# A change to a kernel

A Trainium2 kernel in raw Bass. Each change is traced through the code before it is run; then its result is given, and at the end why.

## The inputs

From the reference program:

~~~python
kernel_name = 'mk_vit_tower_postln_d1_tok_img1024_r4_1ee1a2'
~~~

The reference program's inputs, by name, type and shape:

~~~text
x: float32 [64, 3, 96, 96]
L0_tok_W: float32 [256, 768]
L0_tok_b: float32 [256]
L0_tok_cls_token: float32 [1, 1, 256]
L0_tok_pos_enc: float32 [1, 37, 256]
L0_attn_W_in: float32 [1024, 256]
L0_attn_conv_w: float32 [512, 1, 4]
L0_attn_conv_b: float32 [512]
L0_attn_W_x: float32 [33, 512]
L0_attn_W_dt: float32 [512, 1]
L0_attn_b_dt: float32 [512]
L0_attn_A_log: float32 [512, 16]
L0_attn_D_param: float32 [512]
L0_attn_W_out: float32 [256, 512]
L0_ffn_gate_w: float32 [32, 256]
L0_ffn_expert_gate: float32 [32, 128, 256]
L0_ffn_expert_up: float32 [32, 128, 256]
L0_ffn_expert_down: float32 [32, 256, 128]
L0_ffn_shared_gate_w: float32 [128, 256]
L0_ffn_shared_up_w: float32 [128, 256]
L0_ffn_shared_down_w: float32 [256, 128]
~~~

## The kernel

This version passes the check below. Parts that the changes do not touch are left out, as marked.

~~~python
from contextlib import ExitStack
import concourse.bass as bass
from concourse import mybir
F32 = mybir.dt.float32
BF16 = mybir.dt.bfloat16
I32 = mybir.dt.int32
U32 = mybir.dt.uint32
ALU = mybir.AluOpType
ACT = mybir.ActivationFunctionType
AX = mybir.AxisListType
P = 128
IMAGES, CHANNELS, SIDE, PATCH = 64, 3, 96, 16
GRID = SIDE // PATCH
PATCHES = GRID * GRID
TOKENS = PATCHES + 1
ROWS_ALL = IMAGES * TOKENS
FEATS = CHANNELS * PATCH * PATCH
DM, DI, STATES, TAPS = 256, 512, 16, 4
EXPERTS, TOPK, GROUPS, TOPG, HID = 32, 8, 8, 4, 128
PER_GROUP = EXPERTS // GROUPS
TI = 6
TILES = -(-IMAGES // TI)
N = TI * TOKENS
HALF = N // 2
NP = TI * PATCHES
KF, KM, KI = FEATS // P, DM // P, DI // P
FIRST_IMAGES = IMAGES - (TILES - 1) * TI
ROWS = 2 * STATES
SPLIT = 3 * ROWS
SPLITS = 4
BLOCKS = (ROWS_ALL * TOPK + EXPERTS * (P - 1)) // P
ROW = DM + EXPERTS
EW = 3 * DM
ARENA = EXPERTS * EW
# ... lines 35 to 41 stand in the diff
SCATTERS = (0, 0, 1, 1, 1, 0, 1, 1, 2, 3, 2, 2, 1, 1, 0, 0)
SCATTERS_LAST = (0, 0, 2, 2, 1, 1, 1, 2, 2, 1, 2, 1, 1, 0, 0, 0)
MAGIC = float(2 ** 23)
AHEAD = XG - 3
AT_BASE, AT_ADD, AT_STATS, AT_SHIFT, AT_OUT, AT_SEND = -1, 5, 17, 23, 24, 28
LAST_ROWS = tuple((b, TOPK - 1 - j) for j in range(3) for b in range(2)) + tuple((b, k) for b in range(2) for k in (4, 3, 2, 1, 0))
LAST_HALF = 11
LOGITS = 2 * N
EPS = 1e-5
SMALL = 2.0 ** -11
def images(t):
    return FIRST_IMAGES if t == 0 else TI
def width(t):
    return TOKENS * images(t)
def half(t):
    return width(t) // 2
def row0(t):
    return 0 if t == 0 else FIRST_IMAGES * TOKENS + N * (t - 1)
def scatter_rows(t):
    return -(-half(t) // 16) * 16
def blocks_by(t):
    return ((row0(t) + width(t)) * TOPK + EXPERTS * (P - 1)) // P
def pieces_of(t):
    cut = half(t) // 16 * 16
    return (0, cut), (cut, half(t))
def token_rows(rows, t):
    return rows[row0(t):row0(t) + width(t), :].rearrange("(b p) d -> p b d", b=2)
def cut(buf, t, c=KI):
    return buf[:, 0:c * width(t)].rearrange("p (c n) -> p c n", c=c)
def build(nc, x, w_tok, b_tok, cls_tok, pos, w_in_x, w_in_z, conv_w, conv_b, w_x, w_dt, b_dt, a_log, d_par, w_out,
          gate_w, experts, shared, out, pool_rows, y_rows, bases):
    with ExitStack() as ctx:
# ... lines 74 to 77 left out
        def sem(name):
            return ctx.enter_context(nc.semaphore(name))
# ... lines 80 to 95 left out
        drive = [carve(KI * N) for _ in range(DRIVES)]
        state = [carve(KI * N) for _ in range(2)]
        read = [carve(KI * N) for _ in range(3)]
        b_row = [carve(N) for _ in range(B_ROWS)]
# ... lines 100 to 119 left out
        before = sb("before", [P, P])
# ... lines 121 to 133 left out
        delta, du = [delta_even, delta_odd], [du_even, du_odd]
# ... lines 135 to 205 left out
        BC = [ps("BC0"), ps("BC1")]
# ... lines 207 to 209 left out
        PX, PG, PH, PY = Y, BC, D, [F, K]
        def pair(bank, t):
            return bank[:, 0:2 * width(t)].rearrange("p (c n) -> p c n", c=2)
# ... lines 213 to 226 left out
        cleared = sem("cleared")
        posb_step = sem("posb_step")
        columns_done = sem("columns_done")
        aexp_done = sem("aexp_done")
        inw4_done = sem("inw4_done")
        mixer_setup = sem("mixer_setup")
        filled = sem("filled")
        tok_done = sem("tok_done")
        h0_done = sem("h0_done")
        conv_done = sem("conv_done")
        conv_tanh = sem("conv_tanh")
        x2_done = sem("x2_done")
        dt_done = sem("dt_done")
        rows_done = sem("rows_done")
        bc_split = sem("bc_split")
        dt_taken = sem("dt_taken")
        soft_exp = sem("soft_exp")
        small_done = sem("small_done")
        series_done = sem("series_done")
        product_done = sem("product_done")
        soft_ln = sem("soft_ln")
        soft_sum = sem("soft_sum")
        delta_done = sem("delta_done")
        du_done = sem("du_done")
        bc_done = sem("bc_done")
# ... lines 252 to 258 stand in the diff
        y_added = sem("y_added")
        z_done = sem("z_done")
        z_tanh = sem("z_tanh")
        z2_done = sem("z2_done")
        gated_done = sem("gated_done")
        mixed = sem("mixed")
        stats_done = sem("stats_done")
        mv_done = sem("mv_done")
        refine_step = sem("refine_step")
        rstd_done = sem("rstd_done")
        h1_done = sem("h1_done")
        h1t_done = sem("h1t_done")
        h1t_copied = sem("h1t_copied")
        logits_done = sem("logits_done")
        ex_taken = sem("ex_taken")
        ex_done = sem("ex_done")
        route_step = sem("route_step")
        route_gate = sem("route_gate")
        chosen_done = sem("chosen_done")
        winv_done = sem("winv_done")
        weights_done = sem("weights_done")
        shared_gu = sem("shared_gu")
        shared_tanh = sem("shared_tanh")
        shared_act = sem("shared_act")
        shared_hid = sem("shared_hid")
        shared_out = sem("shared_out")
# ... lines 285 to 312 left out
        hidt_done = sem("hidt_done")
        hidt_copied = sem("hidt_copied")
        down_done = sem("down_done")
        ys_done = sem("ys_done")
        written = [sem(f"written{q}") for q in range(YS)]
        base_in = [sem(f"base_in{q}") for q in range(TOT)]
        gathered = [sem(f"gathered{k}") for k in range(TOPK)]
        gathered_last = [sem(f"gathered_last{k}") for k in range(TOPK)]
        summed = sem("summed")
        ostats_done = sem("ostats_done")
        omv_done = sem("omv_done")
        oeps_done = sem("oeps_done")
        opow_done = sem("opow_done")
        oshift_done = sem("oshift_done")
        out_done = sem("out_done")
        out_sent = [sem(f"out_sent{q}") for q in range(TOT)]
        EMBED_LOADS = [(posb[:], pos), (tokb[:], b_tok), (clsb[:], cls_tok)]
        CONV_LOADS = [(inw_x, w_in_x), (convw, conv_w.broadcast_to([P, TAPS, DI])),
                      (bias, conv_b.broadcast_to([SPLIT, DI]))]
        MIXER_LOADS = [(inw_z[:], w_in_z), (alog[:], a_log), (xw_raw[:], w_x), (dpar[:], d_par), (dt_scale[:], w_dt),
                       (dt_bias[:], b_dt)]
        LATER_LOADS = [(outw[:], w_out), (gatew[:], gate_w), (sharedw[:], shared)]
        CLEARED = 10
        ROUTE = 12
        REFINE = 3
# ... lines 338 to 347 stand in the diff
            nc.gpsimd.tensor_scalar(var_eps[0:h], mv[0:h, :, 1], EPS, None, ALU.add).then_inc(step, 1)
            nc.gpsimd.tensor_scalar(shift[0:h], mv[0:h, :, 0], -1.0, None, ALU.mult).then_inc(step, 1)
            pool.wait_ge(step, done - 1)
            nc.gpsimd.tensor_tensor(rstd[0:h], var_eps[0:h], minus_half[0:h], ALU.pow).then_inc(step, 1)
            pool.wait_ge(step, done)
            nc.gpsimd.tensor_tensor(shift[0:h], shift[0:h], rstd[0:h], ALU.mult).then_inc(ready, 1)
        def rank_bank(t):
            return K if t < TILES - 1 else F
        def both(buf, h):
            return buf[0:h, None, :].broadcast_to([h, 2, EXPERTS])
        block = ctx.enter_context(nc.Block())
        @block.sync
        def _(sp):
            sp.dma_start(tokw, w_tok).then_inc(tokw_in, 16)
            sp.dma_start(cut_patches(patches, 0), x[0][:, :, 0:PATCHES * images(0)]).then_inc(patches_in, 16)
            for to, of in EMBED_LOADS:
                sp.dma_start(to, of).then_inc(embed_in, 16)
            for to, of in CONV_LOADS:
                sp.dma_start(to, of).then_inc(conv_in, 16)
            for to, of in MIXER_LOADS:
                sp.dma_start(to, of).then_inc(mixer_in, 16)
            for to, of in LATER_LOADS:
                sp.dma_start(to, of).then_inc(later_in, 16)
            def load_patches(n):
                sp.wait_ge(tok_done, KM * n)
# ... lines 373 to 381 left out
            for f in range(FILLS):
                lo, hi = f * whole, BLOCKS if f == FILLS - 1 else (f + 1) * whole
                sp.dma_start(pool_rows[lo * P:hi * P, :].rearrange("(b p) d -> p b d", p=P),
                             filler[:, None, :].broadcast_to([P, hi - lo, ROW])).then_inc(filled, 16)
# ... lines 386 to 391 left out
            sp.wait_ge(du_done, TILES)
# ... lines 393 to 437 left out
        def _(pool):
# ... lines 439 to 504 left out
                nc.gpsimd.tensor_tensor(slot1[0:h], slot1[0:h], chosen[0:h], ALU.mult).then_inc(slots_done, 1)
                assert done[0] == ALLOC * (t + 1)
                yield
            def close(t):
                done = [HOT * t]
                def in_turn(ins):
                    done[0] += 1
                    ins.then_inc(hot_step, 1)
                    pool.wait_ge(hot_step, done[0])
                end = ends[(t + 1) % 2]
                in_turn(nc.gpsimd.tensor_scalar(opened[:], fresh[:], 0.0, None, ALU.is_gt))
                in_turn(nc.gpsimd.tensor_tensor(opened[:], opened[:], off_diff[:], ALU.mult))
                in_turn(nc.gpsimd.tensor_tensor(old_off[:], old_off[:], opened[:], ALU.subtract))
                in_turn(nc.gpsimd.tensor_tensor(past[:], block_no[:], both(end, P), ALU.subtract))
                in_turn(nc.gpsimd.tensor_scalar(past[:], past[:], 0.0, None, ALU.is_ge))
                in_turn(nc.gpsimd.tensor_tensor(past_sum[:], past_sum[:], past[:], ALU.add))
            def rows_ready(t):
                if t == 0:
                    pool.wait_ge(filled, 16 * FILLS)
                pool.wait_ge(h1_done, t + 1)
                pool.wait_ge(weights_done, t + 1)
                pool.wait_ge(slot_ready, t + 1)
            def scatter(t, b, k, landed):
                q, r = t % 2, scatter_rows(t)
                nc.gpsimd.indirect_dma_start(
                    out=pool_rows, out_offset=bass.IndirectOffsetOnAxis(ap=slot_of[q][0:r, b, k:k + 1], axis=0),
# ... lines 531 to 543 stand in the diff
                pool.wait_ge(soft_sum, n + 1)
                nc.gpsimd.tensor_tensor(cut(small, n), cut(small, n), cut(series, n), ALU.mult).then_inc(product_done, 1)
            def refine_mixed(t):
                pool.wait_ge(mv_done, t + 1)
                if t > 0:
                    pool.wait_ge(h1_done, t)
                refine(pool, half(t), refine_step, REFINE * (t + 1), rstd_done)
            def pieces(i, s):
                t, n = i - 1, i + 1
                back, mix, front = i >= 1, 0 <= i < TILES, n < TILES
                first, second = ALLOCATE if front else ALLOCATE_LAST
                if back and mix and s == first:
                    allocating[0] = allocation(t)
                if back and mix and s in (first, second):
                    next(allocating[0])
                if i >= 2 and mix:
                    of = SCATTERS if front else SCATTERS_LAST
                    for at in range(sum(of[:s]), sum(of[:s + 1])):
                        if at == 0:
                            rows_ready(i - 2)
                        scatter(i - 2, at // TOPK, at % TOPK, scattered[i % 2])
                if back and front and s == 15:
                    close(t)
            allocating = [None]
            for i in range(-1, TILES):
                for s in range(STATES):
                    g = STATES * i + s
                    if i >= 1 and s == 5:
# ... lines 572 to 580 stand in the diff
                    pool.wait_ge(last_eps, 1)
                    nc.gpsimd.tensor_tensor(rstd[0:HALF], var_eps[0:HALF], minus_half[0:HALF], ALU.pow).then_inc(last_root, 1)
                scatter(TILES - 2, at // TOPK, at % TOPK, scattered[(TILES - 2) % 2])
            rows_ready(TILES - 1)
            for k in reversed(range(TOPK)):
                for b in range(2):
                    scatter(TILES - 1, b, k, scattered_last[k])
            def gather(t, k, b, landed):
                r = scatter_rows(t)
                nc.gpsimd.indirect_dma_start(
                    out=gat[0:r, k, b, :], out_offset=None, in_=y_rows[0:(blocks_by(t) - k) * P, :],
                    in_offset=bass.IndirectOffsetOnAxis(ap=slot_all[0:r, t, b, k:k + 1], axis=0)).then_inc(landed, 16)
            def root(n, h, b):
                pool.wait_ge(oeps_done, n + 1)
                nc.gpsimd.tensor_tensor(rstd[0:h, b], var_eps[0:h, b], minus_half[0:h, b], ALU.pow).then_inc(opow_done, 1)
            def blocks_written(t, k):
                n = blocks_by(t) - k
                for q in range(YS) if k == TOPK - 1 else [(n - 1) % YS]:
                    pool.wait_ge(written[q], 16 * ((n - 1 - q) // YS + 1))
            pool.wait_ge(all_slots, TILES)
            for t in range(TILES - 1):
                for j in range(TOPK):
                    k = TOPK - 1 - j
                    blocks_written(t, k)
                    if t > 0:
# ... lines 606 to 622 left out
        def _(pe):
# ... lines 624 to 634 left out
            def convolve(n, c, k):
# ... lines 636 to 641 left out
                w = width(n)
# ... lines 643 to 653 left out
            def project_dt(n):
# ... lines 655 to 657 left out
                w = width(n)
                for c in range(KI):
                    mm = nc.tensor.matmul(F[:, 0:w], dtw[:, c, :], cut(x2[n % 2], n)[:, c, :], start=(c == 0), stop=(c == KI - 1))
                mm.then_inc(dt_done, 1)
            def project_bc(n):
                if n > 1:
                    pe.wait_ge(base_done, n - 1)
                w = width(n)
                for c in range(KI):
                    mm = nc.tensor.matmul(K[0:SPLIT, N:N + w], xw[:, c].rearrange("p a b -> p (a b)"), cut(x2[n % 2], n)[:, c, :],
                                          start=(c == 0), stop=(c == KI - 1))
                mm.then_inc(rows_done, 1)
            def project_z(i, b):
                if b == 1:
                    pe.wait_ge(z2_done, 2 * i + 1)
                else:
                    if i > 0:
                        pe.wait_ge(rank_taken, i)
                    else:
                        pe.wait_ge(mixer_in, 16 * len(MIXER_LOADS))
                    if i + 1 < TILES:
                        pe.wait_ge(bc_split, SPLITS * (i + 1) + 2)
                w = width(i)
                for c in range(2):
                    for k in range(KM):
                        at = 2 * b + c
                        mm = nc.tensor.matmul(K[:, c * w:(c + 1) * w].rearrange("p (a t) -> p a t", t=TOKENS),
                                              inw_z[:, k, at * P:(at + 1) * P], h0[i % 3][:, k, 0:images(i), :],
                                              start=(k == 0), stop=(k == KM - 1))
                mm.then_inc(z_done, 1)
            def spread(g):
                if (g + 1) % STATES == 0 and g + 1 < STATES * TILES:
                    pe.wait_ge(bc_split, SPLITS * ((g + 1) // STATES + 1))
# ... lines 691 to 697 stand in the diff
                    if 0 <= state_ < STATES * TILES:
                        i, s = divmod(state_, STATES)
                        w = width(i)
                        mm = nc.tensor.matmul(BC[g % 2][:, j * N:j * N + w], sel[:, STATES * j + s, :], bc_rows[i % 2][:, 0:w],
                                              start=True, stop=True)
                mm.then_inc(bc_done, 1)
            def add_x(i):
                w = width(i)
                for c in range(KI):
                    mm = nc.tensor.matmul(Y[c // 2][:, (c % 2) * w:(c % 2 + 1) * w], diag_d[:, c, :], cut(x2[i % 2], i)[:, c, :],
                                          start=False, stop=False, skip_group_check=True)
                mm.then_inc(x_added, 1)
            def add_up(g):
                i, s = divmod(g, STATES)
                if s == 0 and i > 0:
                    pe.wait_ge(gated_done, 2 * i)
                pe.wait_ge(read_done, g + 1)
                w = 2 * width(i)
                for j in range(2):
                    mm = nc.tensor.matmul(Y[j][:, 0:w], ident[:], read[g % 3][:, j * w:(j + 1) * w], start=(s == 0),
                                          stop=(s == STATES - 1), skip_group_check=True)
                mm.then_inc(y_added, 1)
            def add_tokens(t):
                h, a = half(t), images(t) // 2
                pe.wait_ge(z2_done, 2 * t + 2)
# ... lines 723 to 727 left out
            def project_out(t, b):
# ... lines 729 to 734 left out
                for c in range(KI):
                    mm = nc.tensor.matmul(to, cut(gated, t)[:, c, b * h:(b + 1) * h], outw[:, c, :], start=False, stop=(c == KI - 1),
                                          skip_group_check=True)
                mm.then_inc(mixed, 1)
            def turn_h1(t):
                h, w = half(t), width(t)
# ... lines 741 to 746 left out
            def route(t):
                h = half(t)
                pe.wait_ge(h1t_copied, t + 1)
                for b in range(2):
                    for k in range(KM):
                        mm = nc.tensor.matmul(K[0:h, LOGITS + b * EXPERTS:LOGITS + (b + 1) * EXPERTS], cut(h1t, t, KM)[:, k, b * h:(b + 1) * h],
                                              gatew[:, k, :], start=(k == 0), stop=(k == KM - 1))
                mm.then_inc(logits_done, 1)
            def shared_gate_up(t):
                w = width(t)
                if t == TILES - 1:
                    pe.wait_ge(ex_done, t + 1)
                for g in range(2):
                    for k in range(KM):
                        mm = nc.tensor.matmul(K[:, g * w:(g + 1) * w], sharedw[:, k * DM + g * P:k * DM + (g + 1) * P],
                                              cut(h1t, t, KM)[:, k, :], start=(k == 0), stop=(k == KM - 1))
# ... lines 763 to 785 left out
            def pieces(i, s):
                t, n = i - 1, i + 1
                back, mix, front = i >= 1, 0 <= i < TILES, n < TILES
                if front and s == 0:
                    for k in range(KM):
                        convolve(n, 1, k)
                if i == TILES - 1 and s == 2:
                    add_x(i)
                if back and s == 0:
                    add_tokens(t)
                if back and s in (2, 3):
                    project_out(t, s - 2)
                if front and s in (4, 5):
                    convolve(n, 2, s - 4)
                if back and s == 6:
                    turn_h1(t)
                if back and s == 7:
                    route(t)
                    if mix:
                        shared_gate_up(t)
                if front and s in (7, 8):
                    convolve(n, 3, s - 7)
                if back and not mix and s == 8:
                    shared_gate_up(t)
                if back and mix and s == 9:
                    shared_down(t)
                if front and s == 10:
                    project_dt(n)
                if back and s == (10 if mix else 11):
                    rank_chosen(t)
                if front and s == 10:
                    project_bc(n)
                if mix and s in (12, 14):
                    project_z(i, (s - 12) // 2)
                if i + 2 < TILES:
                    if s in (11, 13):
                        project_patches(i + 2, (s - 11) // 2)
                    if s in (14, 15):
                        convolve(i + 2, 0, s - 14)
                if 0 <= i < TILES - 1 and s == 13:
                    add_x(i)
# ... lines 827 to 831 left out
            for i in range(-1, TILES + 1):
                for s in range(STATES):
# ... lines 834 to 836 left out
                    pieces(i, s)
# ... lines 838 to 889 left out
        def _(act):
            act.wait_ge(pick_step, 2)
            nc.scalar.activation(sel[:], pick[:, :, None].broadcast_to([SPLIT, ROWS, P]), ACT.Copy).then_inc(sel_done, 1)
# ... lines 893 to 896 left out
            def tanh_conv(n, b):
# ... lines 898 to 901 left out
                nc.scalar.activation(cut(half_tanh, n)[:, 2 * b:2 * b + 2, :], pair(F, n), ACT.Tanh, scale=0.5).then_inc(conv_tanh, 1)
            def tanh_gate(i, b):
# ... lines 904 to 906 left out
                nc.scalar.activation(cut(tanh_z, i)[:, 2 * b:2 * b + 2, :], pair(K, i), ACT.Tanh, scale=0.5).then_inc(z_tanh, 1)
            def take_dt(n, c):
                if c == 0:
                    act.wait_ge(dt_done, n + 1)
                    if n > 0:
                        act.wait_ge(du_done, n)
                nc.scalar.activation(cut(soft, n)[:, c, :], F[:, 0:width(n)], ACT.Abs, scale=dt_scale[:, c:c + 1], bias=dt_bias[:, c:c + 1])
                last = nc.scalar.activation(cut(delta[n % 2], n)[:, c, :], F[:, 0:width(n)], ACT.Relu, scale=dt_scale[:, c:c + 1],
                                            bias=dt_bias[:, c:c + 1])
                if c == KI - 1:
                    last.then_inc(dt_taken, 1)
            def split(n, part):
                w, at, rows = width(n), SPLITS * n, bc_rows[n % 2]
                if part == 0:
                    act.wait_ge(rows_done, n + 1)
                    if n > 1:
                        act.wait_ge(bc_done, STATES * (n - 1) + 1)
                    nc.scalar.activation(rows[:, 0:w], K[0:SPLIT, N:N + w], ACT.Copy).then_inc(bc_split, 1)
                    return
                act.wait_ge(bc_split, at + 2)
                nc.scalar.activation(mid[:, 0:w], rest[:, 0:w], ACT.Copy)
                nc.scalar.activation(rows[ROWS:2 * ROWS, 0:w], rest[ROWS:2 * ROWS, 0:w], ACT.Copy).then_inc(bc_split, 1)
            def softplus_exp(n):
                act.wait_ge(dt_taken, n + 1)
                nc.scalar.activation(cut(soft, n), cut(soft, n), ACT.Exp, scale=-1.0).then_inc(soft_exp, 1)
            def softplus_series(n):
                act.wait_ge(small_done, n + 1)
                nc.scalar.activation(cut(series, n), cut(small, n), ACT.Identity, scale=-0.5, bias=one_col[:]).then_inc(series_done, 1)
            def softplus_ln(n):
                act.wait_ge(soft_exp, n + 1)
                nc.scalar.activation(cut(half_tanh, n), cut(soft, n), ACT.Ln, bias=one_col[:]).then_inc(soft_ln, 1)
# ... lines 938 to 946 stand in the diff
                    act.wait_ge(scan_done, 2 * (g - 1) + b + 1)
                elif b == 0:
                    act.wait_ge(mixer_setup, 1)
                if s == 0 and b == 0:
                    act.wait_ge(delta_done, i + 1)
                w = width(i)
                for c in range(2):
                    last = nc.scalar.activation(
                        D[b][:, c * w:(c + 1) * w].rearrange("p (a t) -> p a t", t=TOKENS)[:, :, 1:TOKENS],
                        cut(delta[i % 2], i)[:, 2 * b + c, :].rearrange("p (a t) -> p a t", t=TOKENS)[:, :, 1:TOKENS],
                        ACT.Exp, scale=aneg[:, s, 2 * b + c:2 * b + c + 1])
                last.then_inc(decay_done, 1)
            def normalise(t):
                h, q = half(t), t % 2
                act.wait_ge(rstd_done, t + 1)
                if t >= 2:
                    act.wait_ge(scattered[q], scattered_by(t - 2))
                elif t == 0:
                    act.wait_ge(cleared, CLEARED)
                for b in range(2):
                    last = nc.scalar.activation(hrow[q][0:h, b, 0:DM], K[0:h, b * DM:(b + 1) * DM], ACT.Identity,
                                                scale=rstd[0:h, b:b + 1], bias=shift[0:h, b:b + 1])
                last.then_inc(h1_done, 1)
            def copy_h1t(t):
                act.wait_ge(h1t_done, t + 1)
                if t > 0:
                    act.wait_ge(shared_gu, t)
                nc.scalar.activation(cut(h1t, t, KM), pair(K, t), ACT.Copy).then_inc(h1t_copied, 1)
# ... lines 975 to 985 left out
            def shared_gate(t):
# ... lines 987 to 989 left out
                nc.scalar.activation(tanh_s[:, 0:width(t)], K[:, 0:width(t)], ACT.Tanh, scale=0.5).then_inc(shared_tanh, 1)
            def take_ranks(t):
# ... lines 992 to 997 left out
                nc.scalar.activation(rank[0:h], K[0:h, 0:2 * EXPERTS].rearrange("p (b e) -> p b e", b=2), ACT.Copy)
                nc.scalar.activation(count[:], K[:, 2 * EXPERTS:3 * EXPERTS], ACT.Copy).then_inc(rank_taken, 1)
            def slot_numbers(t):
# ... lines 1001 to 1004 left out
                elif t == 0:
                    act.wait_ge(ints_step, 9)
                nc.scalar.activation(slot_of[t % 2][0:h], slot8[0:h], ACT.Copy).then_inc(slot_ready, 1)
                nc.scalar.activation(slot_all[0:h, t], slot8[0:h], ACT.Copy).then_inc(all_slots, 1)
            def weights(t):
                h = half(t)
                act.wait_ge(winv_done, t + 1)
                for b in range(2):
                    last = nc.scalar.activation(hrow[t % 2][0:h, b, DM:ROW], wsel[0:h, b, :], ACT.Copy, scale=winv[0:h, b:b + 1])
                last.then_inc(weights_done, 1)
            def pieces(i, s):
                t, n = i - 1, i + 1
                back, mix, front = i >= 1, 0 <= i < TILES, n < TILES
                if i >= 2 and mix and s == 1:
                    slot_numbers(i - 2)
                if front and s == 1:
                    tanh_conv(n, 0)
                if back and s == 5:
                    normalise(t)
                if back and s == 6:
                    copy_h1t(t)
                if back and s == 7:
                    logit_exp(t)
                if back and s == (7 if mix else 9):
                    shared_gate(t)
                if front and s == 8:
                    tanh_conv(n, 1)
                if front and s == 10:
                    for c in range(KI):
                        if c == KI - 1 and mix:
                            copy_b(STATES * i + s + 3)
                        take_dt(n, c)
                if back and mix and s == 10:
                    take_ranks(t)
                if front and s == 10:
                    split(n, 0)
                if front and s == 11:
                    split(n, 1)
                    softplus_exp(n)
                if mix and s in (12, 14):
                    tanh_gate(i, (s - 12) // 2)
                if back and s == (13 if front else 11):
                    weights(t)
                if front and s == 12:
                    if mix:
                        copy_b(STATES * i + s + 3)
                    nc.scalar.preload_act_table_set("natural_log_exp_and_others")
                    softplus_ln(n)
                    softplus_series(n)
# ... lines 1054 to 1060 stand in the diff
                        if 0 <= g + 1 < STATES * TILES:
                            decays(g + 1, b)
                        if b == 0 and pooled_next and s not in B_FIRST:
                            copy_b(g + 2)
                    pieces(i, s)
            act.wait_ge(table_ready, 2)
            def column_at(b):
                return nc.values_load(at_column[0:1, b:b + 1], engines=[mybir.EngineType.Activation], min_val=0, max_val=EXPERTS - 1,
                                      skip_runtime_bounds_check_because="an expert's number, 0 to 31")
            def copy_x(b):
                act.wait_ge(xt_done, b + 1)
                nc.scalar.activation(xt[b % 2][:], PX[b % 2][:, 0:DM], ACT.Copy).then_inc(xt_copied, 1)
            def gate_tanh(b):
                act.wait_ge(gu_done, b + 1)
                nc.scalar.activation(tanh_g[b % 2][:], PG[b % 2][:, 0:HID], ACT.Tanh, scale=0.5).then_inc(g_tanh, 1)
            def weigh(b, column):
                act.wait_ge(down_done, b + 1)
                if b >= YS:
                    act.wait_ge(written[b % YS], 16 * (b // YS))
                nc.scalar.activation(ys[b % YS], PY[b % 2][:, 0:DM], ACT.Copy,
                                     scale=xg[b % XG][:, bass.ds(column + DM, 1)]).then_inc(ys_done, 1)
            def out_normalise(t, b):
                h = half(t)
                act.wait_ge(oshift_done, t + 1 + (b if t == TILES - 1 else 0))
                nc.scalar.activation(total[t % TOT][0:h, b], total[t % TOT][0:h, b], ACT.Identity, scale=rstd[0:h, b:b + 1],
# ... lines 1086 to 1101 left out
        def _(dve):
# ... lines 1103 to 1112 left out
            for q in range(3):
                for m in range(KM):
                    nc.vector.tensor_copy(h0[q][:, m, :, 0:1], posb[:, m:m + 1, 0:1].broadcast_to([P, TI, 1]))
            def tokens(n):
# ... lines 1117 to 1120 left out
                for m in range(KM):
                    last = nc.vector.tensor_tensor(
                        h0[n % 3][:, m, 0:images(n), 1:TOKENS],
                        F[:, m * np_:(m + 1) * np_].rearrange("p (a t) -> p a t", t=PATCHES),
                        posb[:, m:m + 1, 1:TOKENS].broadcast_to([P, images(n), PATCHES]), ALU.add)
# ... lines 1126 to 1142 left out
            def set_up_mixer():
# ... lines 1144 to 1146 left out
                nc.vector.tensor_scalar(dtw, xw_raw[:, :, 0:1].broadcast_to([P, KI, P]), 0.5, None, ALU.mult)
# ... lines 1148 to 1153 left out
            def silu_conv(n, b):
# ... lines 1155 to 1157 left out
                nc.vector.scalar_tensor_tensor(cut(x2[n % 2], n)[:, 2 * b:2 * b + 2, :], cut(half_tanh, n)[:, 2 * b:2 * b + 2, :], 1.0,
                                               pair(F, n), ALU.add, ALU.mult).then_inc(x2_done, 1)
            def split(n, part):
                w, at = width(n), SPLITS * n
                rows, bank = bc_rows[n % 2], K[:, N:2 * N]
                if part == 0:
                    dve.wait_ge(bc_split, at + 1)
                    nc.vector.tensor_tensor(rest[:, 0:w], bank[0:SPLIT, 0:w], rows[:, 0:w], ALU.subtract).then_inc(bc_split, 1)
                    return
                dve.wait_ge(bc_split, at + 3)
                nc.vector.tensor_tensor(rows[2 * ROWS:SPLIT, 0:w], rest[2 * ROWS:SPLIT, 0:w], mid[2 * ROWS:SPLIT, 0:w],
                                        ALU.subtract).then_inc(bc_split, 1)
            def softplus_small(n):
                dve.wait_ge(soft_exp, n + 1)
                nc.vector.tensor_scalar(cut(small, n), cut(soft, n), SMALL, None, ALU.min).then_inc(small_done, 1)
            def softplus_large(n):
                dve.wait_ge(small_done, n + 1)
                dve.wait_ge(soft_ln, n + 1)
                nc.vector.scalar_tensor_tensor(cut(soft, n), cut(half_tanh, n), ln_small[:], cut(delta[n % 2], n), ALU.max,
                                               ALU.add).then_inc(soft_sum, 1)
            def softplus_sum(n):
                dve.wait_ge(soft_sum, n + 1)
                dve.wait_ge(product_done, n + 1)
                nc.vector.scalar_tensor_tensor(cut(delta[n % 2], n), cut(soft, n), ln_small[:], cut(small, n), ALU.subtract,
                                               ALU.add).then_inc(delta_done, 1)
            def delta_x(n):
# ... lines 1184 to 1206 stand in the diff
                i, s = divmod(g, STATES)
# ... lines 1208 to 1215 stand in the diff
                                        BC[g % 2][:, None, N:N + width(i)].broadcast_to([P, KI, width(i)]),
                                        ALU.mult).then_inc(read_done, 1)
            def silu_z(i, b):
                dve.wait_ge(z_tanh, 2 * i + b + 1)
                nc.vector.scalar_tensor_tensor(cut(z2, i)[:, 2 * b:2 * b + 2, :], cut(tanh_z, i)[:, 2 * b:2 * b + 2, :], 1.0,
                                               pair(K, i), ALU.add, ALU.mult).then_inc(z2_done, 1)
            def gate(t):
                dve.wait_ge(z2_done, 2 * t + 2)
                dve.wait_ge(y_added, STATES * (t + 1))
                if t > 0:
                    dve.wait_ge(mixed, 2 * t)
                for b in range(2):
                    nc.vector.scalar_tensor_tensor(cut(gated, t)[:, 2 * b:2 * b + 2, :], pair(Y[b], t), 0.5,
                                                   cut(z2, t)[:, 2 * b:2 * b + 2, :], ALU.mult, ALU.mult).then_inc(gated_done, 1)
            def moments(t):
                h = half(t)
                dve.wait_ge(mixed, 2 * t + 2)
                if t > 0:
                    dve.wait_ge(rstd_done, t)
                for b in range(2):
                    nc.vector.bn_stats(stats[0:h, b, :], K[0:h, b * DM:(b + 1) * DM]).then_inc(stats_done, 1)
                for b in range(2):
                    dve.wait_ge(stats_done, 2 * t + b + 1)
                    last = nc.vector.bn_aggr(mv[0:h, b, :], stats[0:h, b, :])
                last.then_inc(mv_done, 1)
# ... lines 1241 to 1247 left out
            def shared_expert(t):
                w = width(t)
# ... lines 1250 to 1264 left out
            def router(t):
# ... lines 1266 to 1289 left out
                in_turn(nc.vector.tensor_tensor(
                    masked[0:h].rearrange("p b (g e) -> p b g e", g=GROUPS), score[0:h].rearrange("p b (g e) -> p b g e", g=GROUPS),
                    gmask[0:h, :, :, None].broadcast_to([h, 2, GROUPS, PER_GROUP]), ALU.mult))
# ... lines 1293 to 1341 left out
            def add_blocks(t, g):
                dve.wait_ge(alloc_step, ALLOC * t + 5)
                dve.wait_ge(decay_done, 2 * g + 1)
                nc.vector.tensor_tensor_scan(ends[(t + 1) % 2][:], D[0][:, 0:1].broadcast_to([P, EXPERTS]), fresh[:],
# ... lines 1346 to 1363 left out
            def pieces(i, s):
                t, n = i - 1, i + 1
                back, mix, front = i >= 1, 0 <= i < TILES, n < TILES
                if back and s == 0:
                    gate(t)
                if i >= 2 and mix and s == 0:
                    slots(i - 2)
                if i == TILES - 1 and s == 15:
                    slots(i - 1)
                if front and s == 2:
                    silu_conv(n, 0)
                if back and s == 4:
                    moments(t)
                if front and s == 9:
                    silu_conv(n, 1)
                if back and mix and s == 8:
                    shared_expert(t)
                if back and s in (8, 9, 10):
                    if s == 8:
                        routing[0] = router(t)
                    next(routing[0])
                if i == TILES and s == 1:
                    prepare_last(t - 1)
                if i == TILES and s == 5:
                    last_shift(t)
                if back and mix and s == 9:
                    residual(t)
                if front and s == 11:
                    split(n, 0)
                if mix and s in (13, 15):
                    silu_z(i, (s - 13) // 2)
                if front and s == 13:
                    softplus_large(n)
                if i + 2 < TILES and s == 13 and mix:
                    tokens(i + 2)
                if front and s == 14:
                    softplus_sum(n)
                    delta_x(n)
                    if not mix:
                        tokens(n + 1)
                if i == TILES and s == 11:
                    allocate_last(t)
                    slots(t)
                    close_last(t)
            routing = [None]
            set_up_conv(0)
            tokens(0)
            set_up_conv(1)
            set_up_bias()
            set_up_mixer()
            for i in range(-1, TILES + 1):
                for s in range(STATES):
                    g = STATES * i + s
                    if 0 <= i < TILES:
                        if i >= 1 and s == (14 if i + 1 < TILES else 13):
                            add_blocks(i - 1, g)
                        scan(g, 0)
                        scan(g, 1)
                    if i + 1 < TILES and s == 12:
# ... lines 1423 to 1430 stand in the diff
            for j in range(2):
                nc.vector.scalar_tensor_tensor(past[:, j], past_sum[:, j], 1.0, past_weight[:, j], ALU.mult, ALU.mult,
                                               accum_out=block_expert[:, j:j + 1]).then_inc(expert_done, 1)
            shared_expert(TILES - 1)
            dve.wait_ge(table_done, 1)
            nc.vector.tensor_scalar(at_weight[:], F[0:1, 0:2 * P], float(EW), None, ALU.mult).then_inc(table_ready, 1)
            nc.vector.tensor_copy(at_column[:], F[0:1, 0:2 * P]).then_inc(table_ready, 1)
            residual(TILES - 1)
            def hidden(b):
                dve.wait_ge(g_tanh, b + 1)
                nc.vector.scalar_tensor_tensor(act_g[b % 2][:], tanh_g[b % 2][:], 1.0, PG[b % 2][:, 0:HID], ALU.add,
                                               ALU.mult).then_inc(g_act, 1)
                dve.wait_ge(g_act, b + 1)
                nc.vector.scalar_tensor_tensor(hid[b % 2][:], act_g[b % 2][:], 0.5, PG[b % 2][:, HID:2 * HID], ALU.mult,
                                               ALU.mult).then_inc(hid_done, 1)
            def copy_hid(b):
                dve.wait_ge(hidt_done, b + 1)
                nc.vector.tensor_copy(hidt[b % 2][:], PH[b % 2][:, 0:HID]).then_inc(hidt_copied, 1)
            def add_rows(t, k):
                h = half(t)
                if k == TOPK - 1:
                    dve.wait_ge(base_in[t % TOT], 32 * (t // TOT + 1))
                else:
                    dve.wait_ge(summed, TOPK * t + TOPK - 1 - k)
                dve.wait_ge(gathered[k], 32 * (t + 1))
# ... lines 1456 to 1564 left out
~~~

## The check

Each version is built for the chip and then run in the instruction-level simulator with its race detector on. The run must end, and the outputs must be finite and agree with the reference within bounds. A version can fail by a data race, a semaphore race, a deadlock, NaN or inf, wrong values, a read of memory that it has not written, or a refusal by the build. The simulator fills memory that was never written with NaN and refuses most reads of bytes that still belong to an earlier tile.

## Change 1, to the kernel above

~~~diff
--- before.py
+++ after.py
@@ -35,7 +35,6 @@
 EARLY_EXPERTS = 20
 XG, YS, TOT = 8, 6, 3
 DRIVES, B_ROWS = 4, 4
-OWN = (0,)
 ALLOCATE, ALLOCATE_LAST = (12, 14), (11, 13)
 EARLY_SCATTERS = 6
 B_FIRST = (1, 8, 9, 10, 11, 12, 13, 14)
@@ -252,7 +251,6 @@
         b_copied = sem("b_copied")
         decay_done = sem("decay_done")
         drive_done = sem("drive_done")
-        own_drive = sem("own_drive")
         scan_done = sem("scan_done")
         read_done = sem("read_done")
         x_added = sem("x_added")
@@ -338,10 +336,6 @@
         ALLOC = 16
         HOT = 6
         FILLS = 6
-        def by_pool(g):
-            return g % STATES not in OWN
-        def pooled(g):
-            return sum(by_pool(n) for n in range(g))
         def scattered_by(t):
             return 16 * 16 * (t // 2 + 1)
         def refine(pool, h, step, done, ready):
@@ -531,13 +525,13 @@
                     in_=hrow[q][0:r, b, :], in_offset=None).then_inc(landed, 16)
             def drives(g):
                 i = g // STATES
-                pool.wait_ge(b_copied, pooled(g + 1))
-                if g % STATES == 1:
+                pool.wait_ge(b_copied, g + 1)
+                if g % STATES == 0:
                     pool.wait_ge(du_done, i + 1)
                 if g >= DRIVES:
                     pool.wait_ge(scan_done, 2 * (g - DRIVES + 1))
                 nc.gpsimd.tensor_tensor(cut(drive[g % DRIVES], i), cut(du[i % 2], i),
-                                        b_row[pooled(g) % B_ROWS][:, None, 0:width(i)].broadcast_to([P, KI, width(i)]), ALU.mult
+                                        b_row[g % B_ROWS][:, None, 0:width(i)].broadcast_to([P, KI, width(i)]), ALU.mult
                                         ).then_inc(drive_done, 1)
             def multiply_series(n):
                 pool.wait_ge(series_done, n + 1)
@@ -572,9 +566,12 @@
                         refine_mixed(i - 1)
                     if i + 1 < TILES and s == 14:
                         multiply_series(i + 1)
-                    if 0 <= g + 2 < STATES * TILES and by_pool(g + 2):
+                    if s == 14:
+                        pieces(i, s)
+                    if 0 <= g + 2 < STATES * TILES:
                         drives(g + 2)
-                    pieces(i, s)
+                    if s != 14:
+                        pieces(i, s)
             rows_ready(TILES - 2)
             for at in range(2 * TOPK):
                 if at == EARLY_SCATTERS:
@@ -691,7 +688,7 @@
                     if g < 0:
                         pe.wait_ge(sel_done, 1)
                 if g == 1:
-                    pe.wait_ge(own_drive, 1)
+                    pe.wait_ge(b_copied, 1)
                 if g >= 2:
                     pe.wait_ge(read_done, g - 1)
                 for j, state_ in ((0, g + 1), (1, g)):
@@ -938,9 +935,9 @@
             def copy_b(g):
                 w = width(g // STATES)
                 act.wait_ge(bc_done, g + 1)
-                if pooled(g) >= B_ROWS:
-                    act.wait_ge(drive_done, pooled(g) - B_ROWS + 1)
-                nc.scalar.activation(b_row[pooled(g) % B_ROWS][:, 0:w], BC[(g - 1) % 2][:, 0:w], ACT.Copy).then_inc(b_copied, 1)
+                if g >= B_ROWS:
+                    act.wait_ge(drive_done, g - B_ROWS + 1)
+                nc.scalar.activation(b_row[g % B_ROWS][:, 0:w], BC[(g - 1) % 2][:, 0:w], ACT.Copy).then_inc(b_copied, 1)
             def decays(g, b):
                 i, s = divmod(g, STATES)
                 if g >= 1:
@@ -1054,7 +1051,7 @@
             for i in range(-1, TILES + 1):
                 for s in range(STATES):
                     g = STATES * i + s
-                    pooled_next = 0 <= g + 2 < STATES * TILES and by_pool(g + 2)
+                    pooled_next = 0 <= g + 2 < STATES * TILES
                     if pooled_next and s in B_FIRST and not (s in (11, 13) and i + 1 < TILES):
                         copy_b(g + 2)
                     for b in range(2):
@@ -1184,23 +1181,12 @@
                 dve.wait_ge(delta_done, n + 1)
                 nc.vector.scalar_tensor_tensor(cut(du[n % 2], n), cut(x2[n % 2], n), 0.5, cut(delta[n % 2], n), ALU.mult,
                                                ALU.mult).then_inc(du_done, 1)
-            def drives(g):
-                i = g // STATES
-                dve.wait_ge(bc_done, g + 1)
-                if g % STATES == 0:
-                    dve.wait_ge(du_done, i + 1)
-                nc.vector.tensor_tensor(cut(drive[g % DRIVES], i), cut(du[i % 2], i),
-                                        BC[(g - 1) % 2][:, None, 0:width(i)].broadcast_to([P, KI, width(i)]), ALU.mult
-                                        ).then_inc(own_drive, 1)
             def scan(g, b):
                 i, s = divmod(g, STATES)
                 lo, hi = 2 * b * width(i), 2 * (b + 1) * width(i)
                 dve.wait_ge(decay_done, 2 * g + b + 1)
                 if b == 0:
-                    if by_pool(g):
-                        dve.wait_ge(drive_done, pooled(g + 1))
-                    else:
-                        dve.wait_ge(own_drive, g + 1 - pooled(g + 1))
+                    dve.wait_ge(drive_done, g + 1)
                 nc.vector.tensor_tensor_scan(state[g % 2][:, lo:hi], D[b][:, 0:hi - lo], drive[g % DRIVES][:, lo:hi], 0.0, ALU.mult,
                                              ALU.add).then_inc(scan_done, 1)
             def reads(g):
@@ -1208,8 +1194,8 @@
                 dve.wait_ge(scan_done, 2 * g + 2)
                 if g + 1 == STATES * TILES:
                     dve.wait_ge(bc_done, g + 2)
-                elif by_pool(g + 1):
-                    dve.wait_ge(b_copied, pooled(g + 2))
+                else:
+                    dve.wait_ge(b_copied, g + 2)
                 if g >= 3 and s < 4:
                     dve.wait_ge(y_added, g - 2)
                 nc.vector.tensor_tensor(cut(read[g % 3], i), cut(state[g % 2], i),
@@ -1423,8 +1409,6 @@
                         split(i + 1, 1)
                     if i + 1 < TILES and s == 13:
                         softplus_small(i + 1)
-                    if 0 <= g + 1 < STATES * TILES and not by_pool(g + 1):
-                        drives(g + 1)
                     if 0 <= i < TILES:
                         reads(g)
                     pieces(i, s)
~~~

### Trace

1. Hunks in order.
- `OWN` and the semaphore `own_drive` go, as do `by_pool` and `pooled`.
- Pool `drives`: waits `b_copied` at `g + 1`, waits `du_done` at s == 0 instead of s == 1, and indexes `b_row[g % B_ROWS]`.
- Pool loop: at s == 14, `pieces` runs before `drives(g + 2)`. `drives` is now issued for every state.
- PE `spread(1)` waits `b_copied` 1 instead of `own_drive` 1.
- ACT `copy_b`: waits `drive_done` at `g - B_ROWS + 1` and writes slot `g % 4`. `pooled_next` now covers every state.
- DVE: `drives` and its call go. `scan` waits `drive_done` at `g + 1`, and `reads` waits `b_copied` at `g + 2` except for the last state.

2. Is `copy_b` issued once per state and in order? TILES = ceil(64/6) = 11, so states 0 to 175.
- At i = -1, s = 14, g is -2. 14 is in `B_FIRST`, so `copy_b(0)` is issued.
- At s = 15, `copy_b(1)` follows `decays(0, 0)`.
- In a middle tile, s = 8, 9, 10 give states 10, 11, 12 first. The s = 10 pieces give `STATES * i + s + 3`, state 13, and s = 11 is skipped by the `not (s in (11, 13) ...)` clause. s = 12 gives 14 first, then its pieces give 15, and s = 13 is skipped. s = 14 now gives state 0 of the next tile, and s = 15 gives state 1.
- In the last tile (front false), s = 11 and 13 issue directly, and s = 14 stops because g + 2 = 176.

The order is 0, 1, 2, ..., 175, so `b_copied` = g + 1 means copy g has landed. Only ACT increments it.

3. Which bytes does `copy_b(0)` read? It waits `bc_done` 1 and reads `BC[(0 - 1) % 2]`, which is BC[1]. `spread(-1)` writes BC[(-1) % 2] = BC[1] columns 0:w with state 0, and it is the first increment. For state 16, `copy_b` waits `bc_done` 17 and reads BC[15 % 2] = BC[1], written by `spread(15)`. The width uses `g // STATES` = 1, and spread uses the tile of `state_` = 16, also 1. They agree.

4. Can PE overwrite BC before its readers finish?
- `spread(0)` uses BC[0] first.
- `spread(1)` reuses BC[1], whose only earlier scan-phase reader is now `copy_b(0)`. `pe.wait_ge(b_copied, 1)` covers it.
- `spread(2)` waits `read_done` 1: `reads(0)` waited `b_copied` 2, so `copy_b(1)` and `reads(0)`, both on BC[0], are done.
- `spread(17)` waits `read_done` 16: `reads(15)` waited `b_copied` 17, so `copy_b(16)` on BC[1] is done.

The Trainium skill says that two engines on one PSUM bank and quadrant collide even when both only read. `reads(15)` and `copy_b(16)` both read BC[1]. The `else` branch `dve.wait_ge(b_copied, g + 2)` puts the copy first, so this closes too. `reads(175)` waits `bc_done` 177 and has no copy beside it.

5. Slots of `b_row`. `copy_b(4)` waits `drive_done` 1, that is `drives(0)`, the reader of slot 0. `copy_b(16)` waits 13, that is `drives(12)`, slot 0. Copies 0 to 3 need no wait. Every `drives` is issued on Pool in state order, one increment each, so `drive_done` = g + 1 identifies `drives(g)`. The last value is 176, and `scan(175)` waits 176.

6. Slots of `drive`. `drives(16)` writes drive[0] after `scan_done` 2 * 13 = 26, so both halves of `scan(12)` are done. `scan(16)` waits `drive_done` 17 at b == 0, and half b == 1 follows on the same queue behind that wait. The b == 0 wait already covers the completed write.

7. `du`. `drives(0)` waits `du_done` 1 and `drives(16)` waits 2; states 1 to 15 follow on a queue that has already passed that wait. `delta_x(n)` overwrites du[n % 2] at i = n - 1, s = 14. For n = 2 its old readers are `drives(0..15)`, and DVE has already passed `scan(15)` with `drive_done` 16. Ordered.

8. Does the earlier ACT block at s = 14 close a cycle? `copy_b(16i+16)` stands before `decays(16i+15)`. It needs `spread(16i+15)`, which needs two things.
- `bc_split` 4 * (i + 2): the four increments for tile i + 1 are ACT s = 10, DVE s = 11, ACT s = 11 and the DVE split before s = 13.
- `read_done` 16i + 14, that is `reads(16i+13)`: that one needs `decays` of state 13 (ACT s = 12), `drives` 13 (Pool s = 11) and `b_copied` 16i + 15, state 14's copy at ACT s = 12.

All of these precede the ACT point. The PE loop's call position for `spread` is left out. Even if PE passes its s = 14 pieces first, `project_z(i, 1)` needs only `z2_done` 2i + 1, from DVE s = 13 on ACT s = 12. An `add_up` of state 14 in front would need `decays` 14, issued at ACT s = 13. No edge returns to ACT s = 14.

9. Does Pool s = 14 close a cycle? The order is `multiply_series(i+1)`, `pieces`, `drives(16i+16)`.
- The first needs `soft_sum`, from DVE s = 13, and `series_done`, from ACT s = 12.
- The pieces resume `allocation(t)`, whose body is left out. The visible partner, `add_blocks`, runs on DVE at s = 14 before its scan and needs `alloc_step` 16t + 5 and `decay_done` 2g + 1, issued at ACT s = 13. It does not need `drives(16i+16)`.
- Then `drives(16i+16)` needs `du_done` i + 2: DVE `softplus_sum` at s = 14 needs `product_done`, already issued by Pool, and then `delta_x`. It also needs `copy_b(16i+16)`, shown free in step 8.

With the old order the allocation would have sat behind `du_done`; the swap only advances it. In the last tile `ALLOCATE_LAST` is (11, 13) and no drive follows at s = 14.

10. First tile start. At i = -1, ACT waits at `copy_b(0)` for `spread(-1)`, which needs `sel_done` (ACT's first activation) and `bc_split` 4, all from s <= 12. DVE's `softplus_sum(0)` needs Pool's s = 14 multiply, and that precedes `drives(0)`. `decays(0)` then waits `delta_done` 1, from DVE s = 14, which does not wait on ACT after s = 12. Then `scan(0)` waits `drive_done` 1. No cycle.

11. Legality and removed names. Pool multiplies SBUF `du` by SBUF `b_row`, as for other states; PSUM is read only by ACT, so GpSimd stays off PSUM as the Trainium skill requires. ACT Copy on state 0 is the same operand form. No printed remaining line uses `own_drive`, `pooled`, `by_pool` or `OWN`. The late reuse of the SBUF regions lies in lines left out, though the changed buffers keep their last users: `drives(175)`, already on Pool before, and the scans.

12. Weighing. The riskiest new access is `copy_b(0)` and `copy_b(16)` on ACT reading BC[1]. The waits `pe.wait_ge(b_copied, 1)` and `dve.wait_ge(b_copied, g + 2)` order them against the rewrite and against the DVE read. The riskiest wait is ACT at s = 14, and step 8 finds no return edge. The product itself is unchanged apart from its engine and its second operand, now read from `b_row` instead of `BC`. The forecast is a pass, with the left-out allocation and PE loop lines as the remaining doubt.

Verdict before the run: it passes the check (chance of passing: 90 in 100).

### Result

The version passed the check. It also gave the right result on a Trainium2 chip.

## Why change 1 passed

A near version failed with a data race:

~~~text
PsumBankConflict: PSUM bank conflict (core 0): PE WRITE(BC1) and the earlier Activation READ(BC1) both use PSUM bank 3, partitions 0-31, and nothing orders them: the earlier instruction is Activation instruction #20 and engine PE is only synchronized with Activation instructions through #19.
Prior Instruction I-10819 : ACT Activation wait:S[bc_done]>=1 out=[dt.float32@arena_set+23688:[[24576, 128], [1, 148]]] in=[dt.float32@BC1_set:[[512, 128], [1, 148]], 0, 1, 0] func=ActivationFunctionType.Copy  update:S[b_copied]++1
[cut]
~~~

From that version to this one:

~~~diff
--- before.py
+++ after.py
@@ -567,7 +567,10 @@
                     if i + 1 < TILES and s == 14:
                         multiply_series(i + 1)
+                    if s == 14:
+                        pieces(i, s)
                     if 0 <= g + 2 < STATES * TILES:
                         drives(g + 2)
-                    pieces(i, s)
+                    if s != 14:
+                        pieces(i, s)
             rows_ready(TILES - 2)
             for at in range(2 * TOPK):
@@ -685,4 +688,6 @@
                     if g < 0:
                         pe.wait_ge(sel_done, 1)
+                if g == 1:
+                    pe.wait_ge(b_copied, 1)
                 if g >= 2:
                     pe.wait_ge(read_done, g - 1)
~~~

The place most open to breaking is the first reuse of `BC[1]`. `spread(-1)` puts state 0's row there, and `copy_b(0)` now reads it on ACT after `act.wait_ge(bc_done, g + 1)`. `spread(1)` writes the same bank. For g >= 2 the line `pe.wait_ge(read_done, g - 1)` covers this: `reads(g - 2)` waited for `b_copied` at g, so `copy_b(g - 1)` has finished. At g = 1 that wait does not apply, because no `reads` precedes it.

The added `if g == 1:` / `pe.wait_ge(b_copied, 1)` fills that gap.

The near version lacks these two lines. Its message names exactly this pair: a PE write of BC1 against I-10819, an Activation Copy from BC1 that waits `bc_done` >= 1, increments `b_copied`, and has width 148. That is `copy_b(0)`, since tile 0 has 4 images of 37 tokens. The message states that nothing orders them. The deciding rule is in the message, and the Trainium skill's PSUM page agrees: two engines on one bank and quadrant need a synchronising wait.

In the kernel before the change, `pe.wait_ge(own_drive, 1)` protected this point, because DVE formed state 0's product and read `BC[1]` for it.

The rest holds through matching counts: with every state on Pool, `drive_done` and `b_copied` both equal the state number plus one.

The trace in hindsight. The forecast was right. Step 4 decided it: it found that `copy_b(0)` is the only earlier reader of `BC[1]` and closed it with the wait on `b_copied` 1.

Step 11 is false in "PSUM is read only by ACT": DVE's `reads` also takes `BC[g % 2]`, as step 4 itself states. GpSimd still has no PSUM operand.

The other counts hold on recount: 176 copies in order, `drives(16)` waiting for 26, `copy_b(16)` for 17, `reads(175)` for 177.

Steps 8 and 9 rested partly on left-out lines, the PE call position of `spread` and the body of `allocation`. The pass settles the doubt about a deadlock there in this version. What the old Pool order at s = 14 would do by itself was not run.

To carry over. When a reader of a PSUM bank moves to another engine, check the wait before the first rewrite of that bank separately, since a steady-state wait such as `read_done` may start only at a later trip.
